# A change to a kernel

A Trainium2 kernel in raw Bass for eight cores. Each change is traced through the code before it is run; then its result is given, and at the end why.

## The inputs

From the reference program:

~~~python
kernel_name = 'mk_cond_seq_d2_seqx_r2_253ef5'
~~~

The reference program's inputs, by name, type and shape, before any split over the cores:

~~~text
x: float32 [4, 1024, 512]
itok_B_34_63: int32 [4]
fside_Bx16xSxS_0: float32 [4, 16, 1024, 1024]
condB_theta: float32 [4]
condB_phi: float32 [4]
mask_Bx1xSxS_bk0: bool [4, 1, 1024, 1024]
L0_cond_W_ada: float32 [512, 1024]
L0_cond_b_ada: float32 [1024]
L0_cond_Wq: float32 [512, 512]
L0_cond_bq: float32 [512]
L0_cond_Wk: float32 [512, 512]
L0_cond_bk: float32 [512]
L0_cond_Wv: float32 [512, 512]
L0_cond_bv: float32 [512]
L0_cond_Wo: float32 [512, 512]
L0_cond_bo: float32 [512]
L0_cond_W1: float32 [512, 2048]
L0_cond_b1: float32 [2048]
L0_cond_W2: float32 [2048, 512]
L0_cond_b2: float32 [512]
L0_cond_g2: float32 [512]
L0_cond_beta2: float32 [512]
~~~

## The kernel

This version passes the check below. Parts that the changes do not touch are left out, as marked.

~~~python
import math
import numpy as np
import concourse.bass as bass
from concourse import mybir
from concourse.alu_op_type import AluOpType as ALU
ACT = mybir.ActivationFunctionType
F32 = mybir.dt.float32
F32R = mybir.dt.float32r
BF16 = mybir.dt.bfloat16
U8 = mybir.dt.uint8
I32 = mybir.dt.int32
CORES = 8
P = 128
B, S, D, H, F = 4, 1024, 512, 16, 2048
SHARE = CORES // B
OWN = S // SHARE
CH = 512
NC = S // CH
DH = D // H
KT = D // P
FT = F // P
GH = P // DH
NG = H // GH
NT = OWN // P
NK = S // P
UNITS = NG * NT
STEPS = UNITS * GH
HALVES = 2 * UNITS
HALF = D // 2
TERMS = 3
RING = 13
PROJ = 1 + NC
PROJ_MM = TERMS * KT
EPS = 1e-5
MASKED = -1e30
RESCALE = 4000.0
TWO_PI = 2.0 * math.pi
SIN_MAX = 3.1415925
ROUND = 1.5 * 2.0 ** 23
GELU = 1.702
LAG = 2
NU = 4
WRING = 4
NCN = 4
ADA_W = DH
WARM_X, WARM_ADA, WARM_PROJ = 58, 6, 14
KB = 1024
PARAMS = (("freq", HALF // P), ("turns", 2), ("b_ada", 2 * KT), ("bq", NG), ("bk", NG), ("b1", FT), ("g2", KT), ("beta2", KT))
SPLIT = ((0, 0), (0, 1), (1, 0))
def wait_if(eng, sem, value):
    if value > 0:
        eng.wait_ge(sem, value)
class Memory:
    def __init__(self, nc):
        self.nc, self.at = nc, 0
        self.base = -(-nc.sbuf_base // 64) * 64
    def room(self, nbytes):
        start, self.at = self.at, self.at + -(-nbytes // 32) * 32
        return start
    def put(self, place, name, shape, dt=F32):
        return self.nc.alloc_sbuf_tensor_at(name, shape, dt, offset=self.base + place)
    def new(self, name, shape, dt=F32):
        size = int(np.prod(shape[1:])) * mybir.dt.size(dt)
        return self.put(self.room(size), name, shape, dt)
def build_program(nc, io):
    mem = Memory(nc)
    new, put = mem.new, mem.put
    ident = new("ident", [P, P])
    identr = new("identr", [P, P], F32R)
    small = {n: new(n, s, d) for n, s, d in (
        ("tok_i", [P, 1], I32), ("tim", [P, 1], F32), ("quo", [P, 1], F32), ("rem", [P, 1], F32),
        ("quo_hi", [P, 1], F32R), ("ang", [P, 2, 4], F32), ("turn", [P, 2, 4], F32), ("trig", [P, 2, 4], F32),
        ("scale1", [P, KT], F32), ("shift", [P, KT], F32),
        ("params", [P, io["params"].shape[1]], F32), ("bqs", [P, NG], F32), ("b1s", [P, FT], F32), ("nsin", [P, 2], F32),
        ("stats", [P, NK, 6], F32), ("mom", [P, NK, 2], F32), ("rstd", [P, NK], F32), ("nmr", [P, NK], F32),
        ("stats2", [P, NT, 6], F32), ("mom2", [P, NT, 2], F32), ("rstd2", [P, NT], F32),
        ("negmax", [P, STEPS], F32), ("half_max", [P, GH], F32), ("rowsum", [P, 2, GH], F32), ("rinv", [P, 2, GH], F32),
        ("eps", [P, 1], F32), ("poison", [P, NT], F32), ("rbT", [P, P], F32), ("cn", [P, NCN, P], F32),
        ("silu", [P, KT, ADA_W], F32), ("ada_row", [P, 2 * P], F32))}
    tok_i, tim, quo, rem, quo_hi, ang, turn_, trig = (small[n] for n in (
        "tok_i", "tim", "quo", "rem", "quo_hi", "ang", "turn", "trig"))
    scale1, shift, bqs, b1s, nsin, stats, mom, rstd, nmr = (small[n] for n in (
        "scale1", "shift", "bqs", "b1s", "nsin", "stats", "mom", "rstd", "nmr"))
    stats2, mom2, rstd2, silu, ada_row = (small[n] for n in ("stats2", "mom2", "rstd2", "silu", "ada_row"))
    eps, negmax, half_max, rowsum, rinv, poison, rbT, cn = (small[n] for n in (
        "eps", "negmax", "half_max", "rowsum", "rinv", "poison", "rbT", "cn"))
    params, at = {}, 0
# ... lines 88 to 90 left out
    freq, turns, bada, bq, bk, b1, g2, beta2 = (params[n] for n, _ in PARAMS)
# ... lines 92 to 94 left out
    at_probT, at_mask, at_c = mem.room(32 * KB), mem.room(8 * KB), mem.room(16 * KB)
    at_wqk, at_wraw, at_stage, at_bv = mem.room(8 * KB), mem.room(4 * KB), mem.room(4 * KB), mem.room(2 * KB)
# ... lines 97 to 101 left out
    vst = put(at_v, "vst", [P, NK, D])
    row = [put(at_ring + r * 4 * KB, f"row{r}", [P, S]) for r in range(RING)]
    probT = [put(at_probT + r * 16 * KB, f"probT{r}", [P, GH, NK, P]) for r in range(2)]
# ... lines 105 to 109 left out
    wv_raw = put(at_k[1], "wv_raw", [P, KT, D])
    mask8 = put(at_q + 4 * KB, "mask8", [P, NT, S], U8)
    wv = [put(at_c + p * 8 * KB, f"wv{p}", [P, KT, D], F32R) for p in range(2)]
    bv = put(at_bv, "bv", [P, D])
    wo_raw = put(at_x[1] + 8 * KB, "wo_raw", [P, KT, D])
    wo = [put(a, f"wo{p}", [P, KT, D], F32R) for p, a in enumerate((at_k[0], at_wqk))]
    bo, b2 = (put(at_wraw + i * 2 * KB, n, [P, D]) for i, n in enumerate(("bo", "b2")))
    x2 = put(at_mask, "x2", [P, NT, D])
    hn = put(at_stage, "hn", [P, D])
    hfull = put(at_stage + 2 * KB, "hfull", [P, KT, P])
    hT = [put(at_probT + p * 8 * KB, f"hT{p}", [P, KT, OWN], F32R) for p in range(2)]
    w_raw = [put(at_x[1] + r * 4 * KB, f"w_raw{r}", [P, 2, D]) for r in range(WRING)]
    w_part = [[put(a + p * 4 * KB, f"w_part{r}_{p}", [P, 2, D], F32R) for p in range(2)]
              for r, a in enumerate((at_ring, at_ring + 8 * KB, at_k[1], at_q))]
    at_u = at_ring + 16 * KB
    u = [[put(at_u + (2 * r + p) * 2 * KB, f"u{r}_{p}", [P, OWN], F32R) for p in range(2)] for r in range(NU)]
    sig = [put(at_u + (2 * NU + r) * 2 * KB, f"sig{r}", [P, OWN]) for r in range(2)]
    uf = [put(at_u + (2 * NU + 2 + r) * 2 * KB, f"uf{r}", [P, OWN]) for r in range(2)]
    out_sb = put(at_v, "out_sb", [P, NT, D])
    ps_s = [nc.alloc_psum_tensor(f"ps_s{j}", [P, CH], F32) for j in range(GH)]
    ps_pT = [nc.alloc_psum_tensor(f"ps_pT{r}", [P, CH], F32) for r in range(2)]
    ps_x, ps_ctx = (nc.alloc_psum_tensor(n, [P, CH], F32) for n in ("ps_x", "ps_ctx"))
# ... lines 132 to 155 left out
    rinv_done, rb_turned, rbT_out, pv_done, cn_done, c_hi, c_lo, poison_done = (sem(n) for n in (
        "rinv_done", "rb_turned", "rbT_out", "pv_done", "cn_done", "c_hi", "c_lo", "poison_done"))
    wo_hi, wo_lo, o_mm, x2_done, ln2_step, mom2_done, std2_done, hn_done = (sem(n) for n in (
        "wo_hi", "wo_lo", "o_mm", "x2_done", "ln2_step", "mom2_done", "std2_done", "hn_done"))
    hT_ready, h_aff, h_late, h_hi, h_lo = (sem(n) for n in ("hT_ready", "h_aff", "h_late", "h_hi", "h_lo"))
# ... lines 161 to 163 left out
    SC = 1.0 / math.sqrt(DH)
    EARLY = [("proj", 0), ("proj", 1), ("v", 0), ("v", 1), ("v", 2), ("v", 3), ("proj", 2)]
    TURN_AT = 4
    V_AT = {0: (5,), 1: (6, 7)}
    early_bank = {("proj", 0): ps_x, ("proj", 1): ps_ctx, ("v", 0): ps_x, ("v", 1): ps_ctx, ("v", 2): ps_x,
                  ("v", 3): ps_ctx, ("proj", 2): ps_x, ("v", 4): ps_ctx, ("v", 5): ps_x, ("v", 6): ps_ctx, ("v", 7): ps_x}
    PROJ_AT = {2: (3, 0, 12), 3: (4, 0, 6), 4: (4, 6, 12), 5: (5, 0, 6), 6: (5, 6, 12)}
    for a, first in ((2, 7), (3, 15)):
        for i, (start, n) in enumerate(((first, 2), (first + 2, 3), (first + 5, 3))):
            for k in range(n):
                PROJ_AT[start + k] = (PROJ * a + i, k * PROJ_MM // n, (k + 1) * PROJ_MM // n)
    WQ_AT, WK_AT = {4: 2, 12: 3}, {7: 2, 15: 3}
    POOL_WQK_AT = {1: (12, 12), 2: (22, 26), 3: (38, 43)}
    WO_AT, WO_LOAD_AT = 26, 23
    FIRST_O = UNITS - NT
    OUTPUT_AT = {2 * FIRST_O + 6: 0, 2 * FIRST_O + 8: 1}
    def on_act(s, half):
        return half == 0 or s % GH == 1
    def part_of(n, p):
        a, i = divmod(n, PROJ)
        return qp[a % 2][p][:] if i == 0 else kp[a % 2][p][:, (i - 1) * CH:i * CH]
    def bias_of(n):
        a, i = divmod(n, PROJ)
        return bqs[:, a:a + 1] if i == 0 else bk[:, a:a + 1]
    def proj_bank(n):
        return early_bank[("proj", n)][:] if n < PROJ else ps_x[:]
    def turned_unit(g):
        w = g // 2 - 1
        return w if 0 <= w < UNITS else None
    def weighted_unit(g):
        w = g // 2 - 2
        return w if 0 <= w < UNITS else None
    def finished_unit(g):
        w = (g - 5) // 2
        return w if g % 2 == 1 and 0 <= w < UNITS else None
    C_LAG = 6
    AHEAD = WRING - LAG + 1
    ROTATE_AT = range(4, 4 + 2 * NT, 2)
    EARLY_T = 2
    block = nc.Block()
    with block:
        @block.sync
        def _(sp):
            def load_x(i):
                c, r = divmod(i, NK // 4)
                sp.dma_start(xin[c][:, 2 * r:2 * r + 2, :], io["x"][:, 2 * i:2 * i + 2, :]).then_inc(x_loaded[i], 16)
            def load_wqk(a):
                if a:
                    sp.wait_ge(wq_lo, a)
                    sp.wait_ge(wk_lo, a)
                sp.dma_start(wqk_raw[:], io["wqk"][a]).then_inc(wqk_loaded, 16)
            def load_bias(s):
                un, j = divmod(s, GH)
                a, t = divmod(un, NT)
                if s >= RING:
                    sp.wait_ge(pT_ready, 2 * (s - RING + 1))
                sp.dma_start(row[s % RING][:], io["bias"][a * GH + j, t * P:(t + 1) * P, :]).then_inc(bias_loaded[s % RING], 16)
            def load_w(f):
                r = f % WRING
                if f >= WRING:
                    sp.wait_ge(w_lo, f - WRING + 1)
                elif r < 2:
                    sp.wait_ge(proj_mm, NG * PROJ)
                else:
                    sp.wait_ge(wo_lo, KT)
                sp.dma_start(w_raw[r][:], io["W12"][f]).then_inc(w_loaded[r], 16)
# ... lines 230 to 243 left out
            load_wqk(1)
            for s in range(GH, RING):
                load_bias(s)
            for g in range(HALVES):
                w = turned_unit(g)
                if w is not None:
                    for s in range(GH * w + 2 * (g % 2), GH * w + 2 * (g % 2) + 2):
                        if s + RING < STEPS:
                            load_bias(s + RING)
                if g in (2, 8):
                    load_wqk(2 if g == 2 else 3)
                if WO_LOAD_AT <= g < WO_LOAD_AT + KT:
                    i = g - WO_LOAD_AT
                    if i == 0:
                        sp.wait_ge(proj_mm, NG * PROJ)
                    sp.dma_start(wo_raw[:, i], io["Wo"][:, i]).then_inc(wo_loaded[i], 16)
                if g == WO_LOAD_AT + KT:
                    sp.wait_ge(wk_lo, NG)
                    sp.wait_ge(wq_lo, NG)
# ... lines 263 to 274 left out
        def _(pool):
            pool.memset(ident[:], 0.0).then_inc(ident_step, 1)
            pool.wait_ge(ident_step, 1)
            pool.affine_select(out=ident[:], in_=ident[:], compare_op=ALU.not_equal, fill=1.0, base=0,
                               pattern=[[-1, P]], channel_multiplier=1).then_inc(ident_step, 1)
            pool.wait_ge(ident_step, 2)
            pool.tensor_copy(identr[:], ident[:]).then_inc(ident_step, 1)
            def low_wk(a):
                pool.wait_ge(wk_hi, a + 1)
                pool.tensor_tensor(wqk[1][:, 1], wqk_raw[:, 1], wqk[0][:, 1].bitcast(F32), ALU.subtract).then_inc(wk_lo, 1)
            def low_wq(a):
                pool.wait_ge(wq_hi, a + 1)
                pool.tensor_tensor(wqk[1][:, 0], wqk_raw[:, 0], wqk[0][:, 0].bitcast(F32), ALU.subtract).then_inc(wq_lo, 1)
            def low_wo(kt):
                pool.wait_ge(wo_hi, kt + 1)
                pool.tensor_tensor(wo[1][:, kt], wo_raw[:, kt], wo[0][:, kt].bitcast(F32), ALU.subtract).then_inc(wo_lo, 1)
            def low_context(w):
                pool.wait_ge(c_hi, w + 1)
                a, t = divmod(w, NT)
                cols = slice(t * P, (t + 1) * P)
                pool.tensor_tensor(ctx[1][:, a, cols], cn[:, w % NCN, :], ctx[0][:, a, cols].bitcast(F32), ALU.subtract).then_inc(c_lo, 1)
            def low_w(f):
                r = f % WRING
                pool.wait_ge(w_hi, f + 1)
                pool.tensor_tensor(w_part[r][1][:], w_raw[r][:], w_part[r][0][:].bitcast(F32), ALU.subtract).then_inc(w_lo, 1)
            for kt in range(KT):
                pool.wait_ge(wv_hi, kt + 1)
                pool.tensor_tensor(wv[1][:, kt], wv_raw[:, kt], wv[0][:, kt].bitcast(F32), ALU.subtract).then_inc(wv_lo, 1)
            for s in range(STEPS):
                un, j = divmod(s, GH)
                if j == 0 and un < NT:
                    pool.wait_ge(mask_done, un + 1)
                pool.wait_ge(bias_loaded[s % RING], 16 * (s // RING + 1))
                pool.tensor_tensor(row[s % RING][:], row[s % RING][:], maskneg[:, un % NT, :], ALU.add).then_inc(mask_added, 1)
                if s == GH - 1:
                    pool.tensor_scalar(b1s[:], b1, GELU, None, ALU.mult).then_inc(b1s_done, 1)
                    pool.tensor_scalar(nsin[:], trig[:, 0, 2:4], -1.0, None, ALU.mult).then_inc(nsin_done, 1)
                for a, (first, second) in POOL_WQK_AT.items():
                    if s == first:
# ... lines 314 to 317 left out
                    low_context(un - C_LAG)
            for w in range(UNITS - C_LAG, FIRST_O):
                low_context(w)
            for kt in range(KT):
                low_wo(kt)
            low_context(UNITS - 4)
            low_context(UNITS - 3)
            low_w(0)
            low_context(UNITS - 2)
            low_w(1)
            low_context(UNITS - 1)
            low_w(2)
            low_w(3)
            for t in range(NT):
                pool.wait_ge(hn_done, t + 1)
                pool.wait_ge(rows_loaded, 16 * 2)
                pool.tensor_tensor(x2[:, t, :], x2[:, t, :], b2[:], ALU.add).then_inc(x2b_done, 1)
        @block.tensor
        def _(pe):
            def project(n, lo, hi):
                a, i = divmod(n, PROJ)
                c = max(i - 1, 0)
                if lo == 0:
                    pe.wait_ge(wk_lo if i else wq_lo, a + 1)
                todo = [(kt, x, y) for kt in range(KT) for x, y in SPLIT]
                for m in range(lo, hi):
                    kt, x, y = todo[m]
                    if n < PROJ and m % TERMS == 0:
                        pe.wait_ge(x_lo, c * KT + kt + 1)
                    mm = pe.matmul(proj_bank(n), wqk[x][:, min(i, 1), kt, :], xT[c][y][:, kt, :], start=(m == 0), stop=(m == len(todo) - 1))
                if hi == len(todo):
                    mm.then_inc(proj_mm, 1)
            def values_of(i):
                c, r = divmod(i, NK // 2)
                for kt in range(KT):
                    if i == 0:
                        pe.wait_ge(wv_lo, kt + 1)
                    for x, y in SPLIT:
                        mm = pe.matmul(early_bank[("v", i)][:], xT[c][x][:, kt, r * P:(r + 1) * P], wv[y][:, kt, :],
                                       start=(kt == 0 and x + y == 0), stop=(kt == KT - 1 and x == 1))
                mm.then_inc(v_mm, 1)
            def turn_own(first):
                for r in range(first, first + 2):
                    pe.wait_ge(xn_own, r + 1)
                    for kt in range(KT):
                        tr = pe.transpose(ps_s[kt][:, r * P:(r + 1) * P], xin[0][:, r, kt * P:(kt + 1) * P], ident[:])
                        if r == NK // 2 - 1:
                            tr.then_inc(xT_ready, 1)
            def turn_other():
                for kt in range(KT):
                    pe.wait_ge(xfull_done, kt + 1)
                    for r in range(NK // 2):
                        if kt == 0:
                            pe.wait_ge(xn_other, r + 1)
                        tr = pe.transpose(ps_s[kt][:, r * P:(r + 1) * P], xin[1][:, r, kt * P:(kt + 1) * P], ident[:])
                    tr.then_inc(xT_ready, 1)
            def scores(g):
                un, half = divmod(g, 2)
# ... lines 376 to 380 left out
                else:
                    pe.wait_ge(max_done if half == 0 else half_done, GH * (un if half == 0 else un + 1))
                qcols, kcols = slice(t * P, (t + 1) * P), slice(half * CH, (half + 1) * CH)
                for n, (x, y) in enumerate(SPLIT):
                    for j in range(GH):
                        rows = slice(j * DH, (j + 1) * DH)
                        mm = pe.matmul(ps_s[j][:], qp[a % 2][x][rows, qcols], kp[a % 2][y][rows, kcols], start=(n == 0), stop=(n == TERMS - 1))
                mm.then_inc(qk_done, 1)
            def turn(s):
                pe.wait_ge(exp_done, s + 1)
                for half in range(2):
                    wait_if(pe, pT_out[half], s)
                    for m in range(NK // 2):
                        kt = half * (NK // 2) + m
                        tr = pe.transpose(ps_pT[half][:, m * P:(m + 1) * P], row[s % RING][:, kt * P:(kt + 1) * P], ident[:])
                    tr.then_inc(pT_ready, 1)
            def turn_rb(w):
                pe.wait_ge(rinv_done, w + 1)
                if w == 0:
                    pe.wait_ge(v_done, NK)
                wait_if(pe, cn_done, w)
                for j in range(GH):
                    tr = pe.matmul(ps_ctx[j * DH:(j + 1) * DH, P:2 * P], rinv[:, w % 2, j:j + 1].to_broadcast([P, DH]), ident[:], start=True, stop=True)
                    tr.then_inc(rb_turned, 1)
            def context(w, tiles):
                a = w // NT
                if 0 in tiles:
                    pe.wait_ge(pT_out[0], GH * (w + 1))
                    pe.wait_ge(v_done, NK)
                    pe.wait_ge(rbT_out, w + 1)
                if NK // 2 in tiles:
                    pe.wait_ge(pT_out[1], GH * (w + 1))
                for kt in tiles:
                    for j in range(GH):
                        cols = slice((a * GH + j) * DH, (a * GH + j + 1) * DH)
                        mm = pe.matmul(ps_ctx[j * DH:(j + 1) * DH, 0:P], vst[:, kt, cols], probT[w % 2][:, j, kt, :],
                                       start=(kt == 0), stop=(kt == NK - 1))
                if NK - 1 in tiles:
                    mm.then_inc(pv_done, 1)
            def output(t):
                if t == 0:
                    pe.wait_ge(proj_lo, PROJ * NG)
                elif t == 2:
                    for half in range(2):
                        pe.wait_ge(pT_out[half], STEPS)
                else:
                    pe.wait_ge(x2_done, t - (t > 2))
                for kt in range(KT):
                    for part in range(2):
                        pe.matmul(ps_o[t][:, kt * P:(kt + 1) * P], xT[0][part][:, kt, t * P:(t + 1) * P], identr[:],
                                  start=(kt == 0 and part == 0), stop=False, skip_group_check=True)
                pe.wait_ge(wo_lo, KT)
                pe.wait_ge(c_lo, FIRST_O + t + 1)
                for kt in range(KT):
                    for x, y in SPLIT:
                        mm = pe.matmul(ps_o[t][:], ctx[x][:, kt, t * P:(t + 1) * P], wo[y][:, kt, :], start=False,
                                       stop=(kt == KT - 1 and x == 1), skip_group_check=True)
                mm.then_inc(o_mm, 1)
            def turn_h(t):
                pe.wait_ge(hn_done, t + 1)
                pe.wait_ge(max_done, STEPS)
                for kt in range(KT):
                    tr = pe.transpose(ps_s[t][:, kt * P:(kt + 1) * P], hn[:, kt * P:(kt + 1) * P], ident[:])
                tr.then_inc(hT_ready, 1)
            def keep_warm(n):
                for _ in range(n):
                    pe.transpose(ps_pT[0][:, 0:P], ident[:], ident[:])
# ... lines 448 to 451 left out
            for kt in range(KT):
# ... lines 453 to 457 left out
                for m in range(NG):
                    mm = pe.matmul(ps_x[m * ADA_W:(m + 1) * ADA_W, 0:quarter], silu[:, kt, :],
                                   ada[:, kt, m * quarter:(m + 1) * quarter], start=(kt == 0), stop=(kt == KT - 1))
            mm.then_inc(ada_mm, 1)
            pe.wait_ge(ada_copied, 1)
            for m in range(2):
                tr = pe.transpose(ps_ctx[:, m * P:(m + 1) * P], ada_row[:, m * P:(m + 1) * P], ident[:])
            tr.then_inc(ada_turned, 1)
            keep_warm(WARM_PROJ)
            pe.wait_ge(ada_done, 1)
# ... lines 468 to 482 left out
            for g in range(HALVES + 2):
# ... lines 484 to 500 left out
                    turn(GH * w1 + 2 * half + 1)
                if g in PROJ_AT:
                    n, lo, hi = PROJ_AT[g]
                    if lo == 0:
                        if n == PROJ:
                            pe.wait_ge(v_done, NK)
                        pe.wait_ge(proj_lo, n)
                    project(n, lo, hi)
                if g in OUTPUT_AT:
                    output(OUTPUT_AT[g])
                if g == HALVES:
                    turn_h(0)
            def hidden(f, lo, hi):
                r, cols = f % WRING, slice(lo * P, hi * P)
                if lo == 0:
                    pe.wait_ge(w_lo, f + 1)
                    wait_if(pe, u_done, f - len(ps_u) + 1)
                if lo == 0 and f < len(ps_u):
                    pe.wait_ge(*((pT_out[1], STEPS), (cn_done, UNITS), (x2_done, NT - 1), (x2_done, NT))[f])
                pe.wait_ge(h_lo, hi)
                for kt in range(KT):
                    for x, y in SPLIT:
                        mm = pe.matmul(ps_u[f % len(ps_u)][:, cols], w_part[r][x][:, 0, kt * P:(kt + 1) * P], hT[y][:, kt, cols],
                                       start=(kt == 0 and x + y == 0), stop=(kt == KT - 1 and x == 1))
                if hi == NT:
                    mm.then_inc(u_mm, 1)
            def second(f, t):
                if t == 0:
                    pe.wait_ge(u_lo, f + 1)
                for x, y in SPLIT:
                    mm = pe.matmul(ps_s[t][:], u[f % NU][x][:, t * P:(t + 1) * P], w_part[f % WRING][y][:, 1, :],
                                   start=(f == 0 and x + y == 0), stop=(f == FT - 1 and x == 1))
                mm.then_inc(y_mm, 1)
            turn_h(1)
            turn_rb(UNITS - 1)
            output(2)
            context(UNITS - 1, range(NK))
            hidden(0, 0, EARLY_T)
            hidden(1, 0, EARLY_T)
            turn_h(2)
            output(3)
            hidden(2, 0, EARLY_T)
            hidden(3, 0, EARLY_T)
            turn_h(3)
            for f in range(len(ps_u)):
                hidden(f, EARLY_T, NT)
                if f >= LAG:
                    for t in range(NT):
                        second(f - LAG, t)
            for f in range(len(ps_u), FT - 1):
                hidden(f, 0, NT)
                for t in range(NT if f < FT - 2 else NT // 2):
                    second(f - LAG, t)
# ... lines 554 to 559 left out
        def copy_out(eng, do, s, half):
            un, j = divmod(s, GH)
            eng.wait_ge(pT_ready, 2 * s + half + 1)
            wait_if(eng, pv_done, un - 1)
            do(probT[un % 2][:, j, half * (NK // 2):(half + 1) * (NK // 2), :],
               ps_pT[half][:].rearrange("p (m q) -> p m q", q=P)).then_inc(pT_out[half], 1)
        @block.vector
        def _(dve):
            steps = [0]
            def link(ins):
                steps[0] += 1
                ins.then_inc(cond_step, 1)
                dve.wait_ge(cond_step, steps[0])
            dve.memset(eps[:], EPS).then_inc(eps_set, 1)
            dve.wait_ge(cond_loaded, 16 * 2)
            for half in range(2):
# ... lines 576 to 596 left out
            def ln_link(ins):
                lns[0] += 1
                ins.then_inc(ln_step, 1)
                dve.wait_ge(ln_step, lns[0])
# ... lines 601 to 623 left out
            def parts_own(kt):
                dve.wait_ge(xfull_done, kt + 1)
                dve.tensor_copy(xT[0][0][:, kt, :], xfull[kt % 2][:]).then_inc(x_hi, 1)
                dve.wait_ge(x_hi, kt + 1)
                dve.tensor_tensor(xT[0][1][:, kt, :], xfull[kt % 2][:], xT[0][0][:, kt, :].bitcast(F32), ALU.subtract).then_inc(x_lo, 1)
            def low_other(kt):
                dve.wait_ge(x_hi, KT + kt + 1)
                dve.tensor_tensor(xT[1][1][:, kt, :], ps_s[kt][:], xT[1][0][:, kt, :].bitcast(F32), ALU.subtract).then_inc(x_lo, 1)
            def low_wq(a):
                dve.wait_ge(wq_hi, a + 1)
                dve.tensor_tensor(wqk[1][:, 0], wqk_raw[:, 0], wqk[0][:, 0].bitcast(F32), ALU.subtract).then_inc(wq_lo, 1)
            def low_wk(a):
                dve.wait_ge(wk_hi, a + 1)
                dve.tensor_tensor(wqk[1][:, 1], wqk_raw[:, 1], wqk[0][:, 1].bitcast(F32), ALU.subtract).then_inc(wk_lo, 1)
            def low_w(f):
                r = f % WRING
                dve.wait_ge(w_hi, f + 1)
                dve.tensor_tensor(w_part[r][1][:], w_raw[r][:], w_part[r][0][:].bitcast(F32), ALU.subtract).then_inc(w_lo, 1)
            def low_proj(n):
                dve.wait_ge(proj_hi, n + 1)
                dve.scalar_tensor_tensor(out=part_of(n, 1), in0=proj_bank(n), scalar=bias_of(n), in1=part_of(n, 0).bitcast(F32),
                                         op0=ALU.add, op1=ALU.subtract).then_inc(proj_lo, 1)
            def add_bv(i):
                dve.wait_ge(v_mm, i + 1)
                if i == 0:
                    dve.wait_ge(bv_loaded, 16)
                dve.tensor_tensor(vst[:, i, :], early_bank[("v", i)][:], bv[:], ALU.add).then_inc(v_done, 1)
# ... lines 651 to 655 left out
            dve.wait_ge(silu_done, 2)
            dve.tensor_tensor(turn_[:], trig[:], turn_[:], ALU.mult).then_inc(silu_done, 1)
            dve.wait_ge(silu_done, 3)
            for half in range(2):
# ... lines 660 to 663 left out
            normalise_x(1)
            dve.tensor_scalar(bqs[:], bq, SC, None, ALU.mult).then_inc(bqs_done, 1)
            dve.wait_ge(ada_mm, 1)
            dve.tensor_copy(ada_row[:], ps_x[:, 0:2 * P]).then_inc(ada_copied, 1)
            dve.wait_ge(ada_turned, 1)
            ada_out = ps_ctx[:, 0:2 * P].rearrange("p (m j r) -> p j m r", m=2, r=ADA_W)[:, :, :, 0]
            def pairs(x):
                return x.rearrange("p (j m) -> p j m", m=2)
# ... lines 672 to 692 left out
            def softmax_in(g, j):
                un, half = divmod(g, 2)
                s = GH * un + j
                keys = slice(half * CH, (half + 1) * CH)
                dve.wait_ge(qk_done, g + 1)
                if half == 0:
                    dve.wait_ge(mask_added, s + 1)
                    dve.tensor_tensor_reduce(row[s % RING][:, keys], ps_s[j][:], row[s % RING][:, keys], -1.0, 3.0e38, ALU.add,
                                             ALU.min, half_max[:, j:j + 1]).then_inc(half_done, 1)
                else:
                    dve.wait_ge(half_done, s + 1)
                    dve.tensor_tensor_reduce(row[s % RING][:, keys], ps_s[j][:], row[s % RING][:, keys], -1.0, half_max[:, j:j + 1], ALU.add,
                                             ALU.min, negmax[:, s:s + 1]).then_inc(max_done, 1)
            def inverse(w):
                dve.wait_ge(exp_done, GH * (w + 1))
                wait_if(dve, rb_turned, GH * (w - 1))
                dve.reciprocal(rinv[:, w % 2, :], rowsum[:, w % 2, :]).then_inc(rinv_done, 1)
            def finish_context(w):
                dve.wait_ge(pv_done, w + 1)
                dve.wait_ge(rbT_out, w + 1)
                wait_if(dve, c_lo, w - NCN + 1)
                dve.tensor_tensor(cn[:, w % NCN, :], ps_ctx[:, 0:P], rbT[:], ALU.mult).then_inc(cn_done, 1)
            def out_of(s, half):
                if not on_act(s, half):
                    copy_out(dve, dve.tensor_copy, s, half)
            lns2 = [0]
            def ln2_link(ins):
                lns2[0] += 1
                ins.then_inc(ln2_step, 1)
                dve.wait_ge(ln2_step, lns2[0])
            def residual(t):
                dve.wait_ge(o_mm, t + 1)
                dve.wait_ge(rows_loaded, 16 * 2)
                dve.wait_ge(mask_added, STEPS)
                if t == 0:
                    first_head = negmax[:, 0:GH * NT].rearrange("p (t j) -> p t j", j=GH)[:, :, 0]
                    dve.tensor_scalar(poison[:], first_head, -MASKED, 0.0, ALU.mult, ALU.mult).then_inc(poison_done, 1)
                    dve.wait_ge(poison_done, 1)
                dve.scalar_tensor_tensor(out=x2[:, t, :], in0=ps_o[t][:], scalar=poison[:, t:t + 1], in1=bo[:], op0=ALU.add, op1=ALU.add
                                         ).then_inc(x2_done, 1)
                dve.wait_ge(x2_done, t + 1)
                ln2_link(dve.bn_stats(stats2[:, t, :], x2[:, t, :]))
                dve.bn_aggr(mom2[:, t, :], stats2[:, t, :]).then_inc(mom2_done, 1)
            def normalise_h(t):
                dve.wait_ge(std2_done, t + 1)
                ln2_link(dve.reciprocal(rstd2[:, t:t + 1], rstd2[:, t:t + 1]))
                wait_if(dve, hT_ready, t)
                dve.tensor_scalar(hn[:], x2[:, t, :], mom2[:, t, 0:1], rstd2[:, t:t + 1], ALU.subtract, ALU.mult).then_inc(hn_done, 1)
            def low_h(t):
                dve.wait_ge(h_hi, t + 1)
                cols = slice(t * P, (t + 1) * P)
                dve.tensor_tensor(hT[1][:, :, cols], hfull[:], hT[0][:, :, cols].bitcast(F32), ALU.subtract).then_inc(h_lo, 1)
            def affine_h(t):
                dve.wait_ge(hT_ready, t + 1)
                for kt in range(KT):
                    dve.tensor_scalar(hfull[:, kt, :], ps_s[t][:, kt * P:(kt + 1) * P], g2[:, kt:kt + 1], beta2[:, kt:kt + 1],
                                      ALU.mult, ALU.add).then_inc(h_late, 1)
            for g in range(HALVES):
                w1, w3 = turned_unit(g), finished_unit(g)
                half = g % 2
                if g == 0:
                    add_bv(4)
                if g == 2:
                    add_bv(7)
                softmax_in(g, 0)
                softmax_in(g, 1)
                if w1 is not None:
                    out_of(GH * w1 + 2 * half, 1)
                    if half == 1:
                        inverse(w1)
                softmax_in(g, 2)
                softmax_in(g, 3)
                if g < 2:
                    add_bv(5 + g)
                if w1 is not None:
                    out_of(GH * w1 + 2 * half + 1, 1)
                if w3 is not None:
                    finish_context(w3)
                if g in PROJ_AT and PROJ_AT[g][2] == PROJ_MM:
                    low_proj(PROJ_AT[g][0])
                if g == HALVES - 1:
                    residual(0)
            out_of(STEPS - 4, 1)
            out_of(STEPS - 3, 1)
            inverse(UNITS - 1)
            normalise_h(0)
            residual(1)
            out_of(STEPS - 2, 1)
            out_of(STEPS - 1, 1)
            finish_context(UNITS - 2)
            low_h(0)
            normalise_h(1)
            residual(2)
            low_h(1)
            finish_context(UNITS - 1)
            normalise_h(2)
            low_h(2)
            residual(3)
            normalise_h(3)
            affine_h(3)
            low_h(3)
            def add_sine(t, yv, ov, m, e):
                sn = (trig[:, 0, 2 + m:3 + m], nsin[:, m:m + 1])[e]
                return dve.scalar_tensor_tensor(out=ov[:, :, m, e], in0=yv[:, :, m, 1 - e], scalar=sn,
                                                in1=ov[:, :, m, e], op0=ALU.mult, op1=ALU.add)
            def rotate_residual(t):
                dve.wait_ge(cos_done, t + 1)
                dve.wait_ge(nsin_done, 1)
                yv, ov = (x[:, t, :].rearrange("p (g m e) -> p g m e", m=2, e=2) for x in (x2, out_sb))
                for m in range(2):
                    for e in range(2):
                        last = add_sine(t, yv, ov, m, e)
                last.then_inc(rot_done, 1)
            for f in range(FT):
# ... lines 807 to 810 left out
                dve.scalar_tensor_tensor(out=uf[f % 2][:], in0=ps_u[f % len(ps_u)][:], scalar=b1[:, f:f + 1], in1=sig[f % 2][:],
                                         op0=ALU.add, op1=ALU.mult).then_inc(u_done, 1)
                dve.wait_ge(u_hi, f + 1)
                dve.tensor_tensor(u[f % NU][1][:], uf[f % 2][:], u[f % NU][0][:].bitcast(F32), ALU.subtract).then_inc(u_lo, 1)
                if WRING <= f + AHEAD < FT:
                    low_w(f + AHEAD)
            def finish(t):
# ... lines 818 to 821 left out
                for m in range(2):
                    dve.scalar_tensor_tensor(out=ov[:, :, m, :], in0=yv[:, :, m, :], scalar=trig[:, 1, 2 + m:3 + m],
                                             in1=ov[:, :, m, :], op0=ALU.mult, op1=ALU.add).then_inc(y_done, 1)
                for m in range(2):
                    dve.wait_ge(y_done, 2 * t + m + 1)
# ... lines 827 to 832 left out
        def _(act):
            def root_x(i):
                act.wait_ge(mom_done, i + 1)
                act.activation(rstd[:, 2 * i:2 * i + 2], mom[:, 2 * i:2 * i + 2, 1], ACT.Sqrt, bias=eps[:, 0:1]).then_inc(std_done, 1)
            def high_wq(a):
                act.wait_ge(wqk_loaded, 16 * (a + 1))
                wait_if(act, proj_mm, PROJ * (a - 1) + 1 if a else 0)
                act.activation(wqk_raw[:, 0], wqk_raw[:, 0], ACT.Copy, scale=SC).then_inc(wq_scaled, 1)
                act.wait_ge(wq_scaled, a + 1)
                act.copy(wqk[0][:, 0], wqk_raw[:, 0]).then_inc(wq_hi, 1)
            def high_wk(a):
                act.wait_ge(wqk_loaded, 16 * (a + 1))
                wait_if(act, proj_mm, PROJ * a)
                act.copy(wqk[0][:, 1], wqk_raw[:, 1]).then_inc(wk_hi, 1)
            def high_proj(n):
                act.wait_ge(proj_mm, n + 1)
                if n == 0:
                    act.wait_ge(bqs_done, 1)
                if n == PROJ + 1:
                    act.wait_ge(wv_lo, KT)
                act.activation(part_of(n, 0), proj_bank(n), ACT.Identity, bias=bias_of(n)).then_inc(proj_hi, 1)
            def turn_mask(t):
                if t == 0:
                    act.wait_ge(mask_loaded, 16)
                act.activation(maskneg[:, t, :], mask8[:, t, :], ACT.Copy, scale=MASKED).then_inc(mask_done, 1)
            def normal_x(m):
                act.wait_ge(nmr_done, m - NK // 2 + 1)
                act.activation(xin[1][:, m - NK // 2, :], xin[1][:, m - NK // 2, :], ACT.Identity,
                               scale=rstd[:, m:m + 1], bias=nmr[:, m:m + 1]).then_inc(xn_other, 1)
            def full_own(kt):
                act.wait_ge(xT_ready, kt + 1)
                wait_if(act, x_lo, kt - 1)
                act.activation(xfull[kt % 2][:], ps_s[kt][:], ACT.Identity, scale=scale1[:, kt:kt + 1], bias=shift[:, kt:kt + 1]
                               ).then_inc(xfull_done, 1)
            def parts_other(kt):
                act.wait_ge(xT_ready, KT + kt + 1)
                act.activation(ps_s[kt][:], ps_s[kt][:], ACT.Identity, scale=scale1[:, kt:kt + 1], bias=shift[:, kt:kt + 1]
                               ).then_inc(xfull_done, 1)
                act.wait_ge(xfull_done, KT + kt + 1)
                act.copy(xT[1][0][:, kt, :], ps_s[kt][:]).then_inc(x_hi, 1)
            act.wait_ge(ang_ready, 1)
            act.activation(trig[:], ang[:], ACT.Sin).then_inc(sin_done, 1)
# ... lines 875 to 886 left out
            for kt in range(KT):
                act.copy(wv[0][:, kt], wv_raw[:, kt]).then_inc(wv_hi, 1)
            root_x(2)
            root_x(3)
# ... lines 891 to 902 left out
            def exponential(s):
                un, j = divmod(s, GH)
                act.wait_ge(max_done, s + 1)
                if j == 0:
                    wait_if(act, rinv_done, un - 1)
                act.activation(row[s % RING][:], row[s % RING][:], ACT.Exp, scale=-1.0, bias=negmax[:, s:s + 1],
                               accum_out=rowsum[:, un % 2, j:j + 1]).then_inc(exp_done, 1)
            def out_of(s):
                for half in range(2):
                    if on_act(s, half):
                        copy_out(act, act.copy, s, half)
            def rb_out(w):
                act.wait_ge(rb_turned, GH * (w + 1))
                wait_if(act, cn_done, w)
                act.copy(rbT[:], ps_ctx[:, P:2 * P]).then_inc(rbT_out, 1)
            def high_context(w):
                a, t = divmod(w, NT)
                act.wait_ge(cn_done, w + 1)
                if w == 0:
                    act.wait_ge(v_mm, NK)
                act.copy(ctx[0][:, a, t * P:(t + 1) * P], cn[:, w % NCN, :]).then_inc(c_hi, 1)
            def high_wo(i):
                act.wait_ge(wo_loaded[i], 16)
                act.wait_ge(qk_done, 2 * (UNITS - NT))
                act.wait_ge(proj_mm, NG * PROJ)
                act.copy(wo[0][:, i], wo_raw[:, i]).then_inc(wo_hi, 1)
            def split_w(f):
                r = f % WRING
                act.wait_ge(w_loaded[r], 16 * (f // WRING + 1))
                if f >= WRING:
                    act.wait_ge(y_mm, NT * (f - WRING + 1))
                elif r < 2:
                    act.wait_ge(pT_ready, 2 * (RING * (STEPS // RING) + 2 * (r + 1)))
                else:
                    act.wait_ge(qk_done, HALVES)
                act.copy(w_part[r][0][:], w_raw[r][:]).then_inc(w_hi, 1)
            def root_h(t):
                act.wait_ge(mom2_done, t + 1)
                act.activation(rstd2[:, t:t + 1], mom2[:, t, 1:2], ACT.Sqrt, bias=eps[:, 0:1]).then_inc(std2_done, 1)
            def affine_h(t):
                act.wait_ge(hT_ready, t + 1)
                wait_if(act, h_lo, t)
                for kt in range(KT):
                    aff = act.activation(hfull[:, kt, :], ps_s[t][:, kt * P:(kt + 1) * P], ACT.Identity,
                                         scale=g2[:, kt:kt + 1], bias=beta2[:, kt:kt + 1])
                aff.then_inc(h_aff, 1)
            def high_h(t):
                if t < NT - 1:
                    act.wait_ge(h_aff, t + 1)
                if t == 0:
                    act.wait_ge(pv_done, UNITS - 1)
                act.copy(hT[0][:, :, t * P:(t + 1) * P], hfull[:]).then_inc(h_hi, 1)
            for g in range(HALVES):
                half = g % 2
                w0, w1 = g // 2, turned_unit(g)
                if half == 0 and w1 is not None:
                    exponential(GH * w1 + 2)
                    if weighted_unit(g) is not None:
                        rb_out(weighted_unit(g))
                    out_of(GH * w1)
                    if finished_unit(g - 1) is not None:
# ... lines 964 to 981 left out
            exponential(STEPS - 2)
            rb_out(UNITS - 2)
            high_context(UNITS - 3)
            out_of(STEPS - 4)
            exponential(STEPS - 1)
            out_of(STEPS - 3)
            root_h(0)
            split_w(0)
            out_of(STEPS - 2)
            out_of(STEPS - 1)
            high_context(UNITS - 2)
            affine_h(0)
            high_h(0)
            root_h(1)
            rb_out(UNITS - 1)
            split_w(1)
            affine_h(1)
            high_h(1)
            high_context(UNITS - 1)
            split_w(2)
            root_h(2)
            affine_h(2)
            high_h(2)
            split_w(3)
            root_h(3)
            act.wait_ge(h_late, KT)
            high_h(3)
            act.activation(quo[:], eps[:], ACT.Sigmoid)
            act.wait_ge(b1s_done, 1)
            def cosines(t):
                act.wait_ge(x2b_done, t + 1)
                act.wait_ge(pv_done, UNITS)
                for m in range(2):
                    mul = act.activation(out_sb[:, t, :].rearrange("p (g m e) -> p g m e", m=2, e=2)[:, :, m, :],
                                         x2[:, t, :].rearrange("p (g m e) -> p g m e", m=2, e=2)[:, :, m, :], ACT.Copy,
                                         scale=trig[:, 1, 2 + m:3 + m])
                mul.then_inc(cos_done, 1)
            for f in range(FT):
# ... lines 1020 to 1025 left out
                wait_if(act, y_mm, NT * (f - NU + 1))
                act.copy(u[f % NU][0][:], uf[f % 2][:]).then_inc(u_hi, 1)
                if WRING <= f + AHEAD < FT:
                    split_w(f + AHEAD)
def kernel(**inputs):
# ... lines 1031 to 1034 left out
    def by_unit(a):
        return np.ascontiguousarray(a.reshape(-1, P).T)
    def by_row(a):
        return np.ascontiguousarray(a.reshape(-1, P, a.shape[1]).transpose(1, 0, 2))
# ... lines 1039 to 1049 left out
        def params(b):
            turns = np.repeat(np.concatenate([ins["condB_theta"][b:b + 1], ins["condB_phi"][b:b + 1]])[None, :], P, axis=0)
            return np.ascontiguousarray(np.concatenate(
                [by_unit(freq), turns] + [by_unit(ins[f"L0_cond_{n}"]) for n, _ in PARAMS[2:]], axis=1))
        def own_first(a, axis):
            return np.ascontiguousarray(np.roll(a, -h * OWN, axis=axis))
# ... lines 1056 to 1059 left out
    io = {n: nc.dram_tensor(f"in_{n}", a.shape, mybir.dt.from_np(a.dtype), kind="ExternalInput").ap() for n, a in arrays[0].items()}
    io["out"] = nc.dram_tensor("out", [OWN, D], F32, kind="ExternalOutput").ap()
# ... lines 1062 to 1069 left out
~~~

## The check

Each version is built for the chip and then run in the instruction-level simulator with its race detector on. The run must end, and the outputs must be finite and agree with the reference within bounds. A version can fail by a data race, a semaphore race, a deadlock, NaN or inf, wrong values, a read of memory that it has not written, or a refusal by the build. The simulator fills memory that was never written with NaN and refuses most reads of bytes that still belong to an earlier tile.

## Change 1, to the kernel above

~~~diff
--- before.py
+++ after.py
@@ -116,7 +116,7 @@
     bo, b2 = (put(at_wraw + i * 2 * KB, n, [P, D]) for i, n in enumerate(("bo", "b2")))
     x2 = put(at_mask, "x2", [P, NT, D])
     hn = put(at_stage, "hn", [P, D])
-    hfull = put(at_stage + 2 * KB, "hfull", [P, KT, P])
+    hfull = [put(a, f"hfull{r}", [P, KT, P]) for r, a in enumerate((at_stage + 2 * KB, at_probT + 16 * KB))]
     hT = [put(at_probT + p * 8 * KB, f"hT{p}", [P, KT, OWN], F32R) for p in range(2)]
     w_raw = [put(at_x[1] + r * 4 * KB, f"w_raw{r}", [P, 2, D]) for r in range(WRING)]
     w_part = [[put(a + p * 4 * KB, f"w_part{r}_{p}", [P, 2, D], F32R) for p in range(2)]
@@ -173,10 +173,12 @@
             for k in range(n):
                 PROJ_AT[start + k] = (PROJ * a + i, k * PROJ_MM // n, (k + 1) * PROJ_MM // n)
     WQ_AT, WK_AT = {4: 2, 12: 3}, {7: 2, 15: 3}
-    POOL_WQK_AT = {1: (12, 12), 2: (22, 26), 3: (38, 43)}
+    POOL_WQK_AT = {1: (9, 11), 2: (18, 22), 3: (34, 39)}
     WO_AT, WO_LOAD_AT = 26, 23
     FIRST_O = UNITS - NT
     OUTPUT_AT = {2 * FIRST_O + 6: 0, 2 * FIRST_O + 8: 1}
+    def rb_bank(w):
+        return ps_ctx[:, P:2 * P] if w < UNITS - 1 else ps_x[:, 0:P]
     def on_act(s, half):
         return half == 0 or s % GH == 1
     def part_of(n, p):
@@ -250,7 +252,7 @@
                     for s in range(GH * w + 2 * (g % 2), GH * w + 2 * (g % 2) + 2):
                         if s + RING < STEPS:
                             load_bias(s + RING)
-                if g in (2, 8):
+                if g in (2, 10):
                     load_wqk(2 if g == 2 else 3)
                 if WO_LOAD_AT <= g < WO_LOAD_AT + KT:
                     i = g - WO_LOAD_AT
@@ -324,10 +326,11 @@
             low_context(UNITS - 3)
             low_w(0)
             low_context(UNITS - 2)
+            low_context(UNITS - 1)
             low_w(1)
-            low_context(UNITS - 1)
             low_w(2)
             low_w(3)
+            pool.wait_ge(h_lo, NT)
             for t in range(NT):
                 pool.wait_ge(hn_done, t + 1)
                 pool.wait_ge(rows_loaded, 16 * 2)
@@ -398,16 +401,22 @@
                 pe.wait_ge(rinv_done, w + 1)
                 if w == 0:
                     pe.wait_ge(v_done, NK)
-                wait_if(pe, cn_done, w)
+                if w < UNITS - 1:
+                    wait_if(pe, cn_done, w)
+                else:
+                    pe.wait_ge(x2_done, 2)
                 for j in range(GH):
-                    tr = pe.matmul(ps_ctx[j * DH:(j + 1) * DH, P:2 * P], rinv[:, w % 2, j:j + 1].to_broadcast([P, DH]), ident[:], start=True, stop=True)
+                    tr = pe.matmul(rb_bank(w)[j * DH:(j + 1) * DH], rinv[:, w % 2, j:j + 1].to_broadcast([P, DH]), ident[:], start=True, stop=True)
                     tr.then_inc(rb_turned, 1)
             def context(w, tiles):
                 a = w // NT
                 if 0 in tiles:
                     pe.wait_ge(pT_out[0], GH * (w + 1))
                     pe.wait_ge(v_done, NK)
-                    pe.wait_ge(rbT_out, w + 1)
+                    if w < UNITS - 1:
+                        pe.wait_ge(rbT_out, w + 1)
+                    else:
+                        pe.wait_ge(cn_done, w)
                 if NK // 2 in tiles:
                     pe.wait_ge(pT_out[1], GH * (w + 1))
                 for kt in tiles:
@@ -417,7 +426,7 @@
                                        start=(kt == 0), stop=(kt == NK - 1))
                 if NK - 1 in tiles:
                     mm.then_inc(pv_done, 1)
-            def output(t):
+            def output_x(t):
                 if t == 0:
                     pe.wait_ge(proj_lo, PROJ * NG)
                 elif t == 2:
@@ -425,10 +434,13 @@
                         pe.wait_ge(pT_out[half], STEPS)
                 else:
                     pe.wait_ge(x2_done, t - (t > 2))
+                if t == 3:
+                    pe.wait_ge(rbT_out, UNITS)
                 for kt in range(KT):
                     for part in range(2):
                         pe.matmul(ps_o[t][:, kt * P:(kt + 1) * P], xT[0][part][:, kt, t * P:(t + 1) * P], identr[:],
                                   start=(kt == 0 and part == 0), stop=False, skip_group_check=True)
+            def output(t):
                 pe.wait_ge(wo_lo, KT)
                 pe.wait_ge(c_lo, FIRST_O + t + 1)
                 for kt in range(KT):
@@ -507,6 +519,7 @@
                         pe.wait_ge(proj_lo, n)
                     project(n, lo, hi)
                 if g in OUTPUT_AT:
+                    output_x(OUTPUT_AT[g])
                     output(OUTPUT_AT[g])
                 if g == HALVES:
                     turn_h(0)
@@ -531,17 +544,19 @@
                     mm = pe.matmul(ps_s[t][:], u[f % NU][x][:, t * P:(t + 1) * P], w_part[f % WRING][y][:, 1, :],
                                    start=(f == 0 and x + y == 0), stop=(f == FT - 1 and x == 1))
                 mm.then_inc(y_mm, 1)
+            turn_rb(UNITS - 1)
+            output_x(2)
+            context(UNITS - 1, range(NK))
             turn_h(1)
-            turn_rb(UNITS - 1)
             output(2)
-            context(UNITS - 1, range(NK))
+            output_x(3)
+            output(3)
+            turn_h(2)
             hidden(0, 0, EARLY_T)
             hidden(1, 0, EARLY_T)
-            turn_h(2)
-            output(3)
+            turn_h(3)
             hidden(2, 0, EARLY_T)
             hidden(3, 0, EARLY_T)
-            turn_h(3)
             for f in range(len(ps_u)):
                 hidden(f, EARLY_T, NT)
                 if f >= LAG:
@@ -741,11 +756,11 @@
             def low_h(t):
                 dve.wait_ge(h_hi, t + 1)
                 cols = slice(t * P, (t + 1) * P)
-                dve.tensor_tensor(hT[1][:, :, cols], hfull[:], hT[0][:, :, cols].bitcast(F32), ALU.subtract).then_inc(h_lo, 1)
+                dve.tensor_tensor(hT[1][:, :, cols], hfull[t % 2][:], hT[0][:, :, cols].bitcast(F32), ALU.subtract).then_inc(h_lo, 1)
             def affine_h(t):
                 dve.wait_ge(hT_ready, t + 1)
                 for kt in range(KT):
-                    dve.tensor_scalar(hfull[:, kt, :], ps_s[t][:, kt * P:(kt + 1) * P], g2[:, kt:kt + 1], beta2[:, kt:kt + 1],
+                    dve.tensor_scalar(hfull[t % 2][:, kt, :], ps_s[t][:, kt * P:(kt + 1) * P], g2[:, kt:kt + 1], beta2[:, kt:kt + 1],
                                       ALU.mult, ALU.add).then_inc(h_late, 1)
             for g in range(HALVES):
                 w1, w3 = turned_unit(g), finished_unit(g)
@@ -760,13 +775,15 @@
                     out_of(GH * w1 + 2 * half, 1)
                     if half == 1:
                         inverse(w1)
+                if g == HALVES - 1:
+                    finish_context(w3)
                 softmax_in(g, 2)
                 softmax_in(g, 3)
                 if g < 2:
                     add_bv(5 + g)
                 if w1 is not None:
                     out_of(GH * w1 + 2 * half + 1, 1)
-                if w3 is not None:
+                if w3 is not None and g < HALVES - 1:
                     finish_context(w3)
                 if g in PROJ_AT and PROJ_AT[g][2] == PROJ_MM:
                     low_proj(PROJ_AT[g][0])
@@ -778,17 +795,17 @@
             normalise_h(0)
             residual(1)
             out_of(STEPS - 2, 1)
+            finish_context(UNITS - 2)
             out_of(STEPS - 1, 1)
-            finish_context(UNITS - 2)
+            normalise_h(1)
             low_h(0)
-            normalise_h(1)
+            finish_context(UNITS - 1)
+            low_h(1)
             residual(2)
-            low_h(1)
-            finish_context(UNITS - 1)
             normalise_h(2)
-            low_h(2)
             residual(3)
             normalise_h(3)
+            low_h(2)
             affine_h(3)
             low_h(3)
             def add_sine(t, yv, ov, m, e):
@@ -914,7 +931,7 @@
             def rb_out(w):
                 act.wait_ge(rb_turned, GH * (w + 1))
                 wait_if(act, cn_done, w)
-                act.copy(rbT[:], ps_ctx[:, P:2 * P]).then_inc(rbT_out, 1)
+                act.copy(rbT[:], rb_bank(w)).then_inc(rbT_out, 1)
             def high_context(w):
                 a, t = divmod(w, NT)
                 act.wait_ge(cn_done, w + 1)
@@ -941,9 +958,11 @@
                 act.activation(rstd2[:, t:t + 1], mom2[:, t, 1:2], ACT.Sqrt, bias=eps[:, 0:1]).then_inc(std2_done, 1)
             def affine_h(t):
                 act.wait_ge(hT_ready, t + 1)
-                wait_if(act, h_lo, t)
+                wait_if(act, h_lo, t - 1)
+                if t == 1:
+                    act.wait_ge(pv_done, UNITS)
                 for kt in range(KT):
-                    aff = act.activation(hfull[:, kt, :], ps_s[t][:, kt * P:(kt + 1) * P], ACT.Identity,
+                    aff = act.activation(hfull[t % 2][:, kt, :], ps_s[t][:, kt * P:(kt + 1) * P], ACT.Identity,
                                          scale=g2[:, kt:kt + 1], bias=beta2[:, kt:kt + 1])
                 aff.then_inc(h_aff, 1)
             def high_h(t):
@@ -951,7 +970,7 @@
                     act.wait_ge(h_aff, t + 1)
                 if t == 0:
                     act.wait_ge(pv_done, UNITS - 1)
-                act.copy(hT[0][:, :, t * P:(t + 1) * P], hfull[:]).then_inc(h_hi, 1)
+                act.copy(hT[0][:, :, t * P:(t + 1) * P], hfull[t % 2][:]).then_inc(h_hi, 1)
             for g in range(HALVES):
                 half = g % 2
                 w0, w1 = g // 2, turned_unit(g)
@@ -988,22 +1007,22 @@
             root_h(0)
             split_w(0)
             out_of(STEPS - 2)
+            high_context(UNITS - 2)
             out_of(STEPS - 1)
-            high_context(UNITS - 2)
+            root_h(1)
+            rb_out(UNITS - 1)
             affine_h(0)
             high_h(0)
-            root_h(1)
-            rb_out(UNITS - 1)
             split_w(1)
+            high_context(UNITS - 1)
             affine_h(1)
             high_h(1)
-            high_context(UNITS - 1)
             split_w(2)
+            split_w(3)
             root_h(2)
             affine_h(2)
+            root_h(3)
             high_h(2)
-            split_w(3)
-            root_h(3)
             act.wait_ge(h_late, KT)
             high_h(3)
             act.activation(quo[:], eps[:], ACT.Sigmoid)
~~~

### Trace

1. The diff, in order.
- `hfull` becomes two 2 KB buffers: the stage one, and one at `at_probT + 16 * KB` (inside `probT[1]`).
- `POOL_WQK_AT` steps move earlier; `load_wqk(3)` moves from g=8 to g=10.
- `rb_bank`: unit 15's reciprocal rows go to `ps_x[:, 0:P]`, not `ps_ctx`.
- Pool: `low_context(15)` precedes `low_w(1)`; adds a wait for `h_lo` 4.
- `turn_rb(15)` waits `x2_done` 2; `context(15)` waits `cn_done` 15 instead of `rbT_out` 16.
- `output` splits into `output_x` and `output`; `output_x(3)` also waits `rbT_out` 16.
- The PE tail is reordered.
- DVE: `hfull[t % 2]`; `finish_context(13)` moves earlier in g=31; the tail is reordered.
- ACT: `rb_out` reads `rb_bank(w)`; `affine_h` waits `h_lo` t-1 and, at t=1, `pv_done` 16; the tail is reordered.

2. Constants: NT=4, NK=8, GH=4, UNITS=16, STEPS=64, HALVES=32, FIRST_O=12, PROJ=3, OUTPUT_AT={30:0, 32:1}.

3. Second `hfull`. It is 4·128·4 = 2048 bytes over `probT[1]`, j=0, kt 0..3. `hT` covers at_probT+0..16 KB, so it is clear of it. The last user is unit 15 (odd). Could ACT overwrite it while PE reads? `affine_h(1)` has `if t == 1: act.wait_ge(pv_done, UNITS)`, and `context(15)` increments `pv_done` with its last matmul. That closes the read, and it closes the copies too, which `context(15)` waits for by `pT_out` 64. DVE's `affine_h(3)` follows `finish_context(15)`, which waited `pv_done` 16.

4. Reuse of each half. `affine_h(2)` writes `hfull[0]` after `h_lo` 1, so `low_h(0)` has read it; `low_h(0)` waited `h_hi` 1, so `high_h(0)` has too. DVE's `affine_h(3)` writes `hfull[1]` after `low_h(1)`, which waited `h_hi` 2. Four `h_late` increments reach ACT's wait for KT before `high_h(3)`; `low_h(3)` waits `h_hi` 4. There is no unordered pair.

5. Weight timing. Which of the pair is wq is in a left-out line, so both cases are tested. For a=1, Pool stops before steps 9 and 11, needed only at g=4, while PE needs the parts in g=2 and 3; their biases are among the first 13 loads. For a=2 (18, 22), ACT's halves are at g=4 and 7, concerning steps up to 15. `project(6)` at g=7 needs Pool at most at 22, whose biases come by s=9 (SP g=6). For a=3 (34, 39), `load_wqk(3)` at g=10 needs both lows at 3, so Pool past the insert at 22. ACT converts at g=12 and 15. Bias 34 is issued at SP g=12 (s=21), bias 39 at g≤15 (s=26); PE needs the parts at g=15 and 17. No cycle either way. Overwriting `wqk[1]` stays behind `wq_hi`/`wk_hi`, which stay behind `proj_mm`.

6. Bank for unit 15. The definition of `ps_o` is left out. The printed waits (`proj_lo` for t=0, `x2_done` 1 for t=1, `pT_out` for t=2, `x2_done` 2 for t=3) fit `ps_x` for t=0, 1, 3 and a `ps_pT` bank for t=2. Does `turn_rb(15)` meet DVE's read in `residual(1)`? It waits `x2_done` 2, incremented by that read. Does `output_x(3)` overwrite before ACT copies? It waits `rbT_out` 16. Between them PE writes other banks: `output_x(2)` and `output(2)`, `context(15)` in `ps_ctx`, `turn_h(1)` in `ps_s[1]`. So no bank access is unordered. The four rb matmuls write one 32-partition quadrant each, at legal starts.

7. `context(15)` without `rbT_out` 16: it writes `ps_ctx[:, 0:P]`. `cn_done` 15 means `finish_context(14)` has read it, and that waited `rbT_out` 15, so ACT's copy of unit 14's rb is over. ACT's `rb_out(15)` now reads `ps_x`. The bank has one user until `finish_context(15)`; `hidden(1)` waits `cn_done` 16.

8. Split accumulation. `output_x(2)` starts its bank once; `context(15)` and `turn_h(1)` use other banks before `output(2)` adds with start=False. The PSUM page of the Trainium skill says a starting matmul clears bits only over its own bank and quadrants. So the partial sum survives. For t=3 the start clears the rb remains in `ps_x`, then sums.

9. DVE in g=31: `finish_context(13)` now stands before `softmax_in(31, 2)`. Can PE be held on that softmax first? `context(13)` needs `pT_out` 56 and `rbT_out` 14 (ACT g=30). The order inside the PE loop is partly left out, but even after `turn(59)` it needs only exp 59 and `pT_out` 59, whose DVE half, `out_of(58, 1)`, precedes the finish. `output(0)` at g=30 needs `c_lo` 13, from unit 12 finished at g=29. `c_lo` 10 is supplied by Pool. Closed.

10. Tail, first part. DVE: out(62), finish(14), out(63). Finish(14) needs `pv_done` 15. If `context(14)` ends after `turn(63)`, that turn needs `pT_out` 63, given by the copies of 62 already queued ahead on both engines. ACT's `high_context(14)` before out(63) needs `cn_done` 15, same chain. Then `root_h(1)` has `mom2_done` 2 and `rb_out(15)` gets `rb_turned` 64: PE needs `x2_done` 2 and `rinv_done` 16, both earlier on DVE.

11. Tail, middle. `affine_h(0)` needs `turn_h(0)` from g=32. DVE: `normalise_h(1)`, `low_h(0)`, finish(15) with `pv_done` 16; PE reaches it before `turn_h(1)`. ACT: `high_context(15)` gets `cn_done` 16, then `affine_h(1)` with `hT_ready` 2. `output(2)` needs `c_lo` 15 and `output(3)` 16; Pool has only `low_w(0)` before them, whose `w_hi` 1 comes early. `residual(2)` gets `o_mm` 3.

12. Tail, last. ACT's `split_w(2)`, `split_w(3)` need loads gated by `wo_lo` and `qk_done` 32. Root_h(2) → `normalise_h(2)` → `turn_h(2)`, which follows `output(3)`. `residual(3)` gets `o_mm` 4; `root_h(3)` follows `affine_h(2)`, which needs `hT_ready` 3: met. `normalise_h(3)` waits `std2_done` 4 and `hT_ready` 3; PE runs hidden(0), hidden(1) with `h_lo` 2 and `w_lo` 2, available since `low_h(1)`, then `turn_h(3)`. `low_h(2)`, `low_h(3)` bring `h_lo` to 4, freeing Pool; `cosines` comes after `high_h(3)`, so it waits on nothing behind it. No cycle.

13. `hn` stays guarded: normalise t waits `hT_ready` t. `rb_bank(w)[rows]` slices a view with one index, the same kind of partial indexing as `io["wqk"][a]`; base 32j is fine.

14. Weighing: no fault emerges. The riskiest access is `hfull[1]` over `probT[1]`, closed by `act.wait_ge(pv_done, UNITS)`; next is rb in `ps_x`, closed by `x2_done` 2 and `rbT_out` 16. The remaining doubt is the left-out PE loop order. The forecast is a pass.

Verdict before the run: it passes the check (chance of passing: 88 in 100).

### Result

The version passed the check. It also gave the right result on a Trainium2 chip.

## Why change 1 passed

A near version failed with a data race:

~~~text
PsumBankConflict: PSUM bank conflict (core 0): Activation READ(ps_ctx) and the earlier PE WRITE(ps_ctx) both use PSUM bank 7, partitions 0-31, and nothing orders them: the earlier instruction is PE instruction #393 and engine Activation is only synchronized with PE instructions through #380.
Prior Instruction I-1047 :  PE Matmult out=[dt.float32@ps_ctx_set:[[512, 32], [1, 128]]] in=[dt.float32@probT0_111_set+128:[[4096, 128], [1, 128]], dt.float32@vst_97_set+512:[[4096, 128], [1, 32]]] start_tensor_calc=False stop_tensor_calc=False tile_size=(128, 32) tile_position=(0, 0) 
[cut]
~~~

From that version to this one (the hunks that bear on the fault; 5 others are left out):

~~~diff
--- before.py
+++ after.py
@@ -178,8 +178,6 @@
     FIRST_O = UNITS - NT
     OUTPUT_AT = {2 * FIRST_O + 6: 0, 2 * FIRST_O + 8: 1}
-    def ctx_cols(w):
-        return slice(w % 2 * 2 * P, w % 2 * 2 * P + P)
-    def rb_cols(w):
-        return slice(w % 2 * 2 * P + P, w % 2 * 2 * P + 2 * P)
+    def rb_bank(w):
+        return ps_ctx[:, P:2 * P] if w < UNITS - 1 else ps_x[:, 0:P]
     def on_act(s, half):
         return half == 0 or s % GH == 1
@@ -404,7 +402,10 @@
                 if w == 0:
                     pe.wait_ge(v_done, NK)
-                wait_if(pe, rbT_out, w - 1)
+                if w < UNITS - 1:
+                    wait_if(pe, cn_done, w)
+                else:
+                    pe.wait_ge(x2_done, 2)
                 for j in range(GH):
-                    tr = pe.matmul(ps_ctx[j * DH:(j + 1) * DH, rb_cols(w)], rinv[:, w % 2, j:j + 1].to_broadcast([P, DH]), ident[:], start=True, stop=True)
+                    tr = pe.matmul(rb_bank(w)[j * DH:(j + 1) * DH], rinv[:, w % 2, j:j + 1].to_broadcast([P, DH]), ident[:], start=True, stop=True)
                     tr.then_inc(rb_turned, 1)
             def context(w, tiles):
@@ -413,5 +414,8 @@
                     pe.wait_ge(pT_out[0], GH * (w + 1))
                     pe.wait_ge(v_done, NK)
-                    wait_if(pe, cn_done, w - 1)
+                    if w < UNITS - 1:
+                        pe.wait_ge(rbT_out, w + 1)
+                    else:
+                        pe.wait_ge(cn_done, w)
                 if NK // 2 in tiles:
                     pe.wait_ge(pT_out[1], GH * (w + 1))
@@ -419,5 +423,5 @@
                     for j in range(GH):
                         cols = slice((a * GH + j) * DH, (a * GH + j + 1) * DH)
-                        mm = pe.matmul(ps_ctx[j * DH:(j + 1) * DH, ctx_cols(w)], vst[:, kt, cols], probT[w % 2][:, j, kt, :],
+                        mm = pe.matmul(ps_ctx[j * DH:(j + 1) * DH, 0:P], vst[:, kt, cols], probT[w % 2][:, j, kt, :],
                                        start=(kt == 0), stop=(kt == NK - 1))
                 if NK - 1 in tiles:
@@ -923,6 +931,6 @@
             def rb_out(w):
                 act.wait_ge(rb_turned, GH * (w + 1))
-                wait_if(act, cn_done, w - 1)
-                act.copy(rbT[:, w % 2, :], ps_ctx[:, rb_cols(w)]).then_inc(rbT_out, 1)
+                wait_if(act, cn_done, w)
+                act.copy(rbT[:], rb_bank(w)).then_inc(rbT_out, 1)
             def high_context(w):
                 a, t = divmod(w, NT)
~~~

The place most easily broken is `ps_ctx`, which holds the context sums in `0:P` and, through unit 14, the reciprocal rows in `P:2 * P`. The rule is the PSUM page's, and the message applies it: two engines may not access one bank and quadrant together, even at disjoint columns.

The near version gave two units separate columns, but its `context` waited only `wait_if(pe, cn_done, w - 1)`. PE could therefore write context sums while ACT read `rb_cols(w)`. The message shows an ACT read of bank 7, partitions 0-31, against PE #393, with ACT ordered only through #380. The write reads `probT0` at +128 and `vst` at +512, so it is kt=1, j=0 of unit 0 or 2. The reader is likely `rb_out` of that same unit, since `rb_turned` covers only the earlier rb matmuls.

This version restores `pe.wait_ge(rbT_out, w + 1)` for units 0 to 14. Only unit 15 drops it, and there `rb_bank` moves the rows to `ps_x`. Then `cn_done` 15 covers DVE's last read and, since `finish_context(14)` waited `rbT_out` 15, ACT's. In `ps_x`, `x2_done` 2 guards entry and `rbT_out` 16 guards `output_x(3)`.

The trace in hindsight. Steps 6 and 7 decided it: unit 15's rows get a bank whose entry and exit are both ordered, and `context(15)` is left with no ACT reader in `ps_ctx`. Step 3 closes the other new placement, `hfull[1]` over `probT[1]`, by `pv_done` 16. One detail of step 5 is wrong: Pool does not stop before steps 9 and 11, because the printed loop adds the mask for step `s` first and only then tests `if s == first`. The pauses therefore fall after the adds of steps 9 and 11, which leaves the argument intact. Step 6 inferred `ps_o` from its waits, a guess that the later waits of `hidden` for `x2_done` 3 and 4 support. Steps 5, 9 and 10 rested partly on left-out PE and ACT loop lines. The pass settles their deadlock doubts in the simulator, and the chip run also gave the right result.

To carry over. When a change drops a wait or moves a small result between columns of a shared PSUM bank, check every pair of engines by bank and quadrant. Separate columns order nothing; a semaphore must order the accesses, or another bank or quadrant must keep them apart.
